# A change to a kernel

A Trainium2 kernel in raw Bass. Each change is traced through the code before it is run; then its result is given, and at the end why.

## The inputs

The reference program's inputs, by name, type and shape:

~~~text
x: float32 [2048, 128]
adj: float32 [2048, 2048]
L0_gnn_W: float32 [128, 128]
L0_gnn_bias: float32 [128]
L0_gnn_b: float32 [1]
L0_ffn_gate_w: float32 [128, 16]
L0_ffn_gate_b: float32 [16]
L0_ffn_w1: float32 [16, 128, 256]
L0_ffn_w2: float32 [16, 128, 256]
L0_ffn_w3: float32 [16, 256, 128]
L1_gnn_W1: float32 [64, 128]
L1_gnn_W2: float32 [64, 64]
L1_gnn_W3: float32 [64, 128]
L1_gnn_U1: float32 [2, 128, 128]
L1_gnn_U2: float32 [2, 128, 128]
L1_gnn_ln_g: float32 [128]
L1_gnn_ln_b: float32 [128]
L1_ffn_Wr: float32 [128, 8]
L1_ffn_br: float32 [8]
L1_ffn_W1: float32 [8, 128, 256]
L1_ffn_b1: float32 [8, 256]
L1_ffn_W2: float32 [8, 256, 128]
L1_ffn_b2: float32 [8, 128]
L1_ffn_gamma: float32 [128]
L1_ffn_beta: float32 [128]
~~~

## The kernel

This version passes the check below. Parts that the changes do not touch are left out, as marked.

~~~python
import math
from contextlib import ExitStack
import concourse.bass as bass
from concourse import mybir
ALU = mybir.AluOpType
ACT = mybir.ActivationFunctionType
F32 = mybir.dt.float32
BF16 = mybir.dt.bfloat16
I32 = mybir.dt.int32
U32 = mybir.dt.uint32
AX_X = mybir.AxisListType.X
P = 128
N = 2048
D = 128
NT = N // P
CH = 512
NC = N // CH
TPC = CH // P
LN_EPS = 1e-5
class Chain:
    def __init__(self, eng, sem):
        self.eng, self.sem, self.base, self.n = eng, sem, 0, 0
    def mark(self, ins):
        ins.then_inc(self.sem, 1)
        self.n += 1
    def sync(self):
        self.eng.wait_ge(self.sem, self.base + self.n)
    def link(self, ins):
        self.mark(ins)
        self.sync()
    def enter(self, i, per):
        self.outer, self.per = self.n, per
        self.base = i * per + self.outer
# ... lines 34 to 36 left out
        self.base, self.n = 0, self.outer + times * self.per
def bcast(ap, shape):
    return ap.to_broadcast(shape)
def build(nc, x, adj, L0_gnn_W, L0_gnn_bias, L0_gnn_b, L0_ffn_gate_w, L0_ffn_gate_b, L0_ffn_w1,
# ... lines 41 to 43 left out
    with ExitStack() as ctx:
        def sb(name, shape, dt=F32):
            return ctx.enter_context(nc.sbuf_tensor(name, shape, dt))
        def sem(name):
            return ctx.enter_context(nc.semaphore(name))
        adjT = sb("adjT", [P, NT, N], BF16)
        big = sb("big", [P, 16384])
        res = sb("res", [P, NT, D])
# ... lines 52 to 57 left out
        rstd = sb("rstd", [P, NT])
        newt = sb("newt", [P, NT])
        ident = sb("ident", [P, P])
        identb = sb("identb", [P, P], BF16)
        ones = sb("ones", [P, P])
        hacc = sb("hacc", [P, NT, D])
        xa2 = sb("xa2", [P, NT, D])
# ... lines 65 to 67 left out
        bank = ctx.enter_context(nc.psum_tensor("bank", [P, 8, CH], F32))
# ... lines 69 to 87 left out
        def inv_std(ch, ts=slice(0, NT)):
            inv_root(ch, rstd[:, ts], var[:, ts], newt[:, ts])
        def mean_var(ch, ts=slice(0, NT), eps=LN_EPS):
# ... lines 91 to 110 left out
        slots_lo, e1, e2, pm, acc, yT, wraw, wT = carve(
# ... lines 112 to 119 left out
        pm = pm.rearrange("p (s n) -> p s n", s=4)
# ... lines 121 to 125 left out
        nmr = sb("nmr", [P, NT])
        v2, y2, t2 = (sb(s, [P, 2, NT]) for s in ("v2", "y2", "t2"))
        ld_w, ld_b, ld_bias = sem("ld_w"), sem("ld_b"), sem("ld_bias")
        ld_x = [sem(f"ld_x{c}") for c in range(NC)]
        adj_ld = [sem(f"adj_ld{k}") for k in range(NS)]
        consts, identities = sem("consts"), sem("identities")
        ach_v, ach_a, ach_p = sem("ach_v"), sem("ach_a"), sem("ach_p")
        wn_ready, nmr_ready, xn_ready, wnT_done, wnT_out, wT_done, wT_out, bias_in = (sem("a_" + s) for s in (
            "wn_ready", "nmr_ready", "xn_ready", "wnT_done", "wnT_out", "wT_done", "wT_out", "bias_in"))
        tr_done, tr_out, s_done, s_free, exp_done, pm_ready, pm_used = (sem("a_" + s) for s in (
            "tr_done", "tr_out", "s_done", "s_free", "exp_done", "pm_ready", "pm_used"))
        acc_done, sum_done, sum_read, yT_out, proj_done, x_done = (sem("a_" + s) for s in (
            "acc_done", "sum_done", "sum_read", "yT_out", "proj_done", "x_done"))
        E, H = L0_ffn_w1.shape[0], L0_ffn_w1.shape[2]
        HC = H // P
        SB = 2 * P
# ... lines 142 to 149 stand in the diff
        xs, yb = (v.rearrange("p (k a d) -> p k a d", k=NB, a=2) for v in (xs, yb))
        xsT = xsT.rearrange("p (k n) -> p k n", k=2)
        sil, gb = (v.rearrange("p (k c n) -> p k c n", k=2, c=HC) for v in (sil, gb))
        small = sb("small", [P, P])
        parts = sb("parts", [P, 3, NT, D], BF16)
        room, at = parts[:, :, :, :].rearrange("p k t d -> p (k t d)").bitcast(F32), [0]
        def part(n):
            at[0] += n
            assert at[0] <= 3 * NT * D // 2
            return room[:, at[0] - n:at[0]]
        xgT, gatew, gateb, upper = part(CH), part(E), part(E), part(P)
        gl = part(NT * E).rearrange("p (t e) -> p t e", t=NT)
# ... lines 162 to 171 stand in the diff
        slotno = part(TPC * E).rearrange("p (t e) -> p t e", t=TPC)
        posf = part(2 * NT).rearrange("p (k t) -> p k t", k=2)
        gsm = part(4 * NT).rearrange("p (k t) -> p k t", k=4)
        iotai, iotaf, first_row = part(MB).bitcast(I32), part(MB), part(E)
        tab = part(8 * E).rearrange("p (k e) -> p k e", k=8)
        rows_m = part(6 * MB).rearrange("p (k m) -> p k m", k=6)
        pos = part(2 * NT).bitcast(U32).rearrange("p (k t) -> p k t", k=2)
        block_e, block_at = part(MB).bitcast(I32), part(MB).bitcast(I32)
# ... lines 180 to 192 stand in the diff
        (ld_g, b_iota, b_upper, ln_ready, xg_ready, xT_done, xT_out, gl_done, l21, e21, oh_ready, rank_done, pos_ready,
         block_ready, at_ready, tail_ready, scattered, rsum_done, rsum_out, rsum_in) = (sem("b_" + v) for v in (
             "ld_g", "iota", "upper", "ln_ready", "xg_ready", "xT_done", "xT_out", "gl_done", "l21", "e21", "oh_ready",
             "rank_done", "pos_ready", "block_ready", "at_ready", "tail_ready", "scattered", "rsum_done", "rsum_out",
             "rsum_in"))
        b_ld, b_xld, b_st = ([sem(f"{v}{k}") for k in range(NB)] for v in ("b_ld", "b_xld", "b_st"))
        b_got = [sem(f"b_got{c}") for c in range(NC)]
        zeros_ready, zeroed = sem("zeros_ready"), sem("zeroed")
        (t_done, t_out, h_done, sil_done, g_ready, d_done, y_out, b_x) = (sem("b_" + v) for v in (
            "t_done", "t_out", "h_done", "sil_done", "g_ready", "d_done", "y_out", "x_done"))
        def pair_of(jp, c):
            return adjT[:, 2 * jp:2 * jp + 2, c * CH:(c + 1) * CH]
        def two(ap):
            return ap.rearrange("p (k n) -> p k n", k=2)
        with nc.Block() as block:
            @block.sync
            def _(sp):
# ... lines 210 to 213 left out
                sp.dma_start(biasb, bcast(L0_gnn_bias.rearrange("(a n) -> a n", a=1), [P, D])).then_inc(ld_bias, 16)
                sp.dma_start(gatew, L0_ffn_gate_w).then_inc(ld_g, 16)
                sp.dma_start(gateb, bcast(L0_ffn_gate_b.rearrange("(a n) -> a n", a=1), [P, E])).then_inc(ld_g, 16)
                def load(m):
                    k = m % NB
                    e = bass.ds(sp.value_load(block_e[0:1, m:m + 1], min_val=0, max_val=E - 1), 1)
                    if m >= NB:
                        sp.wait_ge(d_done, m - NB + 1)
                    sp.dma_start(wb1[:, k, :], L0_ffn_w1[e].rearrange("a p h -> (a p) h")).then_inc(b_ld[k], 16)
# ... lines 223 to 245 stand in the diff
                    c, q = divmod(u, NC)
                    if u >= NS:
                        pool.wait_ge(tr_done, 2 * (u - NS) + 2)
                    pool.dma_start(slot[u % NS], adj[c * CH:(c + 1) * CH, q * CH:(q + 1) * CH].rearrange(
                        "(s p) n -> p s n", p=P)).then_inc(adj_ld[u % NS], 16)
                load(0)
# ... lines 252 to 254 left out
                for m in (ident, identb):
                    nc.gpsimd.affine_select(out=m[:, :], in_=m[:, :], compare_op=ALU.not_equal, fill=1.0, base=0,
                                            pattern=[[-1, P]], channel_multiplier=1).then_inc(identities, 1)
                nc.gpsimd.memset(ones[:, :], 1.0).then_inc(consts, 1)
                nc.gpsimd.memset(onesb[:, :], 1.0).then_inc(consts, 1)
                pool.wait_ge(ld_x[NC - 1], 16)
# ... lines 261 to 267 stand in the diff
                nc.gpsimd.memset(cum[:, 0, :], 0.0).then_inc(b_upper, 1)
                pool.wait_ge(ld_bias, 16)
                pool.wait_ge(wn_ready, NT)
                pool.wait_ge(xn_ready, NT)
                for c in range(NC):
                    ts = slice(c * TPC, (c + 1) * TPC)
                    nc.gpsimd.tensor_tensor(res[:, ts, :], res[:, ts, :], bcast(biasb.unsqueeze(1), [P, TPC, D]),
                                            ALU.add).then_inc(bias_in, 1)
                for u in range(NS, NC * NC):
# ... lines 277 to 305 stand in the diff
                def norms(tiles):
                    ts = slice(tiles.start, tiles.stop)
                    for t in tiles:
                        dve.wait_ge(ld_x[t // TPC], 16)
                        ch.mark(nc.vector.bn_stats(stats[:, t, :], res[:, t, :]))
# ... lines 311 to 317 left out
                    for t in tiles:
                        nc.vector.tensor_scalar(wn[:, t, :], res[:, t, :], mean[:, t:t + 1], y2[:, 1, t:t + 1],
                                                ALU.subtract, ALU.mult).then_inc(wn_ready, 1)
                def add(c, p):
# ... lines 322 to 328 left out
                    elif p > 1:
                        dve.wait_ge(acc_done, c * (NP - 1) + p - 1)
                        nc.vector.tensor_tensor(acc, acc, pm[:, q % 4, :], ALU.add).then_inc(acc_done, 1)
                def invert(c):
                    dve.wait_ge(sum_done, c + 1)
                    nc.vector.reciprocal(rs[:, :], bank[:, 7, 0:TPC]).then_inc(sum_read, 1)
                def settle(c):
# ... lines 336 to 338 left out
                    for i in range(TPC):
                        t = c * TPC + i
                        nc.vector.scalar_tensor_tensor(out=res[:, t, :], in0=bank[:, 4 + c % 2, i * P:(i + 1) * P],
                                                       scalar=rs[:, i:i + 1], in1=res[:, t, :], op0=ALU.mult,
                                                       op1=ALU.add).then_inc(x_done, 1)
                    for i in range(TPC):
                        t = c * TPC + i
                        dve.wait_ge(x_done, t + 1)
                        ch.mark(nc.vector.bn_stats(stats[:, t, :], res[:, t, :]))
                def ln_of(c):
                    ts = slice(c * TPC, (c + 1) * TPC)
                    ch.sync()
                    mean_var(ch, ts)
                def ln_end(c):
                    ts = slice(c * TPC, (c + 1) * TPC)
# ... lines 354 to 369 stand in the diff
                    ch.link(nc.vector.tensor_copy(idx[:, :, ts], i8[:, ts, 0:2].rearrange("p t k -> p k t")))
                    ch.link(nc.vector.tensor_tensor(oh, bcast(idx[:, :, ts].unsqueeze(3), b4),
                                                    bcast(iotaf[:, 0:E].unsqueeze(1).unsqueeze(1), b4), ALU.is_equal))
                    ch.link(nc.vector.tensor_tensor(ohs[:, ts, :], oh[:, 0, :, :], oh[:, 1, :, :], ALU.add))
                    for t in range(ts.start, ts.stop):
                        w = nc.vector.tensor_tensor(cum[:, t + 1, :], cum[:, t, :], ohs[:, t, :], ALU.add)
                        if t == ts.stop - 1:
                            w.then_inc(oh_ready, 1)
# ... lines 378 to 383 stand in the diff
                    dve.wait_ge(rank_done, c + 1)
                    ch.link(nc.vector.tensor_tensor(
                        slotno, bank[:, 7, P:P + TPC * E].rearrange("p (t e) -> p t e", t=TPC),
                        bcast(first_row.unsqueeze(1), [P, TPC, E]), ALU.add))
                    ch.link(nc.vector.tensor_tensor(oh, oh, bcast(slotno.unsqueeze(1), b4), ALU.mult))
                    ch.link(nc.vector.tensor_reduce(posf[:, :, ts], oh, AX_X, ALU.add))
                    nc.vector.tensor_copy(pos[:, :, ts], posf[:, :, ts]).then_inc(pos_ready, 1)
                norms(range(0, TPC))
                norms(range(TPC, NT))
                def take_wnT(c):
                    dve.wait_ge(wnT_done, c + 1)
                    nc.vector.tensor_copy(xnT[:, c * CH:(c + 1) * CH], bank[:, 5, :]).then_inc(wnT_out, 1)
                take_wnT(1)
                take_wnT(2)
                for q in range(NQ):
# ... lines 399 to 404 left out
                    nc.vector.tensor_tensor(two(pm[:, q % 4, :]), two(e2[:, q % EB, :]), pair_of(p, c), ALU.mult
# ... lines 406 to 408 left out
                    if q:
                        add((q - 1) // NP, (q - 1) % NP)
# ... lines 411 to 419 stand in the diff
                        settle(c - 1)
# ... lines 421 to 432 stand in the diff
                settle(NC - 1)
# ... lines 434 to 439 stand in the diff
                cm = cmp_.rearrange("p (m e) -> p m e", m=MB)
                bm = [P, MB, E]
                ch.mark(nc.vector.tensor_scalar(tab[:, STEP_C, 0:MAXB], iotaf[:, 0:MAXB], float(SB), None, ALU.mult))
                ch.link(nc.vector.tensor_copy(tab[:, COUNT, :], bank[:, 7, P + TPC * E:P + (TPC + 1) * E]))
                ch.link(nc.vector.tensor_tensor(tab[:, TAIL, :], tab[:, COUNT, :], first_row, ALU.add))
                nc.vector.tensor_copy(tail_at, tab[:, TAIL, :]).then_inc(tail_ready, 1)
                ch.link(nc.vector.tensor_tensor(cnt3, bcast(tab[:, COUNT, :].unsqueeze(2), [P, E, MAXB]),
# ... lines 447 to 452 left out
                ch.link(nc.vector.tensor_reduce(rows_m[:, BE_, :], cm, AX_X, ALU.add))
                ch.mark(nc.vector.tensor_tensor(cm, cm, bcast(tab[:, BLOCKS, :].unsqueeze(1), bm), ALU.mult))
                nc.vector.tensor_scalar(block_e, rows_m[:, BE_, :], float(E - 1), None, ALU.min).then_inc(block_ready, 1)
                ch.sync()
                ch.link(nc.vector.tensor_reduce(rows_m[:, BS_, :], cm, AX_X, ALU.add))
                ch.link(nc.vector.tensor_tensor(rows_m[:, SLOT_, :], iotaf, rows_m[:, BS_, :], ALU.subtract))
                ch.link(nc.vector.tensor_scalar(rows_m[:, SLOT_, :], rows_m[:, SLOT_, :], float(SB), None, ALU.mult))
# ... lines 460 to 487 stand in the diff
                        dve.wait_ge(d_done, m - 1)
                    nc.vector.tensor_tensor(gb[:, m % 2, :, :], sil[:, m % 2, :, :],
                                            bank[:, 4 + m % 2, :].rearrange("p (c n) -> p c n", c=HC),
# ... lines 491 to 504 stand in the diff
                    tile_stats(ch, res, range(c * TPC, (c + 1) * TPC))
                ch.sync()
            @block.scalar
            def _(act):
                ch = Chain(act, ach_a)
                def xn_of(tiles, k):
                    act.wait_ge(nmr_ready, k)
                    for t in tiles:
                        nc.scalar.activation(xn[:, t, :], res[:, t, :], ACT.Identity, bias=nmr[:, t:t + 1],
                                             scale=y2[:, 0, t:t + 1]).then_inc(xn_ready, 1)
                def take_adjT(q):
                    act.wait_ge(tr_done, q + 1)
                    nc.scalar.activation(pair_of(q % NP, q // NP), two(bankb[:, 6, :]), ACT.Copy
                                         ).then_inc(tr_out, 1)
# ... lines 519 to 526 stand in the diff
                        act.wait_ge(gl_done, c)
                    nc.scalar.activation(xgT, bank[:, 4 + c % 2, :], ACT.Copy).then_inc(xT_out, 1)
                act.dma_start(bs[:, :], bcast(L0_gnn_b.rearrange("(a n) -> a n", a=1), [P, 1])).then_inc(ld_b, 16)
                act.wait_ge(wnT_done, 1)
                nc.scalar.activation(xnT[:, 0:CH], bank[:, 5, :], ACT.Copy).then_inc(wnT_out, 1)
# ... lines 532 to 535 left out
                for q in range(NQ):
# ... lines 537 to 545 left out
                    nc.scalar.activation(e2[:, q % EB, :], e1[:, q % 2, :], ACT.Exp, scale=8.0).then_inc(exp_done, 1)
                    if q + 1 < NQ:
                        take_adjT(q + 1)
                    if q in (0, 1, 2):
                        xn_of(range((q + 1) * TPC, (q + 2) * TPC), 2)
# ... lines 551 to 564 stand in the diff
                for c in range(NC):
# ... lines 566 to 573 stand in the diff
                    act.wait_ge(t_done, m + 1)
# ... lines 575 to 584 stand in the diff
                    nc.scalar.activation(sil[:, m % 2, :, :], bank[:, 2 + m % 2, :].rearrange("p (c n) -> p c n", c=HC),
                                         ACT.Silu).then_inc(sil_done, 1)
            @block.tensor
            def _(pe):
# ... lines 589 to 618 left out
                def gather(q):
# ... lines 620 to 625 left out
                    if p == 0 and c >= 2:
                        pe.wait_ge(x_done, (c - 1) * TPC)
# ... lines 628 to 632 left out
                def finish(c):
                    pe.wait_ge(acc_done, (c + 1) * (NP - 1))
                    if c:
                        pe.wait_ge(pos_ready, c)
                    for t in range(TPC):
                        for k in range(2):
                            mm = nc.tensor.matmul(bank[:, 7, t:t + 1], acc[:, k * CH + t * P:k * CH + (t + 1) * P],
                                                  ones[:, 0:1], start=(k == 0), stop=(k == 1))
# ... lines 641 to 643 left out
                        mm = nc.tensor.matmul(bank[:, 4 + c % 2, t * P:(t + 1) * P], yT[:, t * P:(t + 1) * P], wT,
                                              start=True, stop=True)
                    mm.then_inc(proj_done, 1)
# ... lines 647 to 654 stand in the diff
                        pe.wait_ge(ld_g, 32)
                    pe.wait_ge(xT_out, c + 1)
                    pe.wait_ge(sum_read, c + 1)
                    for i in range(TPC):
                        mm = nc.tensor.matmul(bank[:, 7, (i + 1) * E:(i + 2) * E], xgT[:, i * P:(i + 1) * P], gatew,
                                              start=True, stop=True)
                    mm.then_inc(gl_done, 1)
                def rank(c):
                    last = c == NC - 1
                    if c == 0:
                        pe.wait_ge(b_upper, 2)
# ... lines 666 to 674 left out
                    mm.then_inc(rank_done, 1)
# ... lines 676 to 682 left out
                score(2)
                turn_wn(2)
                for q in range(NQ):
# ... lines 686 to 691 stand in the diff
                        nc.tensor.transpose(bank[:, 5, 0:D], wraw, ident[:, :]).then_inc(wT_done, 1)
                        pe.wait_ge(consts, 2)
                    if q + 2 < NQ:
                        turn_adj(q + 2)
                    gather(q)
                    if q + AHEAD < NQ:
# ... lines 698 to 708 stand in the diff
                gate_logits(NC - 1)
                rank(NC - 1)
                for c in range(NC):
                    for jt in range(NT):
                        mm = nc.tensor.matmul(bank[0:1, c, :], onesb[:, 0:1], adjT[:, jt, c * CH:(c + 1) * CH],
                                              start=(jt == 0), stop=(jt == NT - 1))
                    mm.then_inc(rsum_done, 1)
                for t in range(NT):
                    pe.wait_ge(rsum_out, t // TPC + 1)
                    mm = nc.tensor.matmul(bank[:, 4, t:t + 1], kk[0:1, t * P:(t + 1) * P], ones[0:1, 0:1],
                                          start=True, stop=True)
                mm.then_inc(rsum_done, 1)
                pe.wait_ge(rsum_in, 1)
                def turn(m):
                    pe.wait_ge(b_xld[m % NB], 16 * (m // NB + 1))
# ... lines 724 to 735 stand in the diff
                                                  gb[:, m % 2, c, a * P:(a + 1) * P], wb3[:, m % NB, c, :],
                                                  start=(c == 0), stop=(c == HC - 1))
                    mm.then_inc(d_done, 1)
                turn(0)
                for m in range(MB):
                    if m + 1 < MB:
                        turn(m + 1)
                    pe.wait_ge(t_out, m + 1)
                    pe.wait_ge(b_ld[m % NB], 48 * (m // NB + 1))
# ... lines 745 to 754 left out
        finish_early = sem("finish_early")
        if stop_after == "B":
            with nc.Block() as block:
                @block.sync
                def _(sp):
                    sp.dma_start(out.rearrange("(t p) d -> p t d", p=P), res[:, :, :]).then_inc(finish_early, 16)
# ... lines 761 to 804 left out
        Z = sb("Z", [P, 2, G])
# ... lines 806 to 822 left out
        def names(prefix, *n):
            return [sem(prefix + "_" + x) for x in n]
# ... lines 825 to 838 left out
        HCD = HD // P
# ... lines 840 to 869 left out
        with nc.Block() as block:
            @block.sync
            def _(sp):
# ... lines 873 to 887 left out
                sp.dma_start(b2all.rearrange("p e d -> p (e d)"),
                             bcast(L1_ffn_b2.rearrange("(a e) d -> a (e d)", a=1), [P, ED * D])).then_inc(d_ld, 16)
# ... lines 890 to 894 left out
                sp.dma_start(brb, bcast(L1_ffn_br.rearrange("(a n) -> a n", a=1), [P, ED])).then_inc(d_ld, 16)
                for c in range(NC):
                    sp.wait_ge(d_out, c + 1)
                    sp.dma_start(out.rearrange("(t p) d -> p t d", p=P)[:, c * TPC:(c + 1) * TPC, :],
                                 res[:, c * TPC:(c + 1) * TPC, :]).then_inc(d_store, 16)
                sp.wait_ge(d_store, 16 * NC)
            @block.gpsimd
            def _(pool):
# ... lines 903 to 910 left out
                for t in range(NT):
                    nc.gpsimd.tensor_tensor(res[:, t, :], res[:, t, :], lnb[:, :], ALU.add).then_inc(c_resb, 1)
# ... lines 913 to 958 left out
            def _(dve):
# ... lines 960 to 989 left out
                def split():
                    dve.wait_ge(split_p, 1)
                    nc.vector.tensor_tensor(r3(xfT), h[:, :, :], parts[:, 0, :, :], ALU.subtract).then_inc(split_r, 1)
# ... lines 993 to 1074 left out
                def group(n, g):
# ... lines 1076 to 1183 left out
                    nc.vector.reciprocal(fsc[:, b, :], S(EM)).then_inc(f_ready, 1)
# ... lines 1185 to 1193 left out
                nc.vector.tensor_copy(xnT[:, N - CH:N - GW], bank[:, LAST[0], 0:GW]).then_inc(c_xT_v, 1)
                dve.wait_ge(c_kk, n * NC + NC)
                nc.vector.tensor_copy(kk[:, N - CH:N - GW], bank[:, LAST[0], 0:GW]).then_inc(c_kk_v, 1)
# ... lines 1197 to 1259 left out
                def two_norms(ts):
# ... lines 1261 to 1276 left out
                    for t in tiles:
                        nc.vector.tensor_scalar(h[:, t, :], res[:, t, :], mean[:, t:t + 1], rstd[:, t:t + 1],
                                                ALU.subtract, ALU.mult).then_inc(d_xn, 1)
# ... lines 1280 to 1286 left out
                nc.vector.tensor_scalar(meanb, ones[:, :], one[15], 1.0 / N, ALU.mult, ALU.mult).then_inc(d_meanb, 1)
# ... lines 1288 to 1306 left out
                nc.vector.tensor_tensor(one[6], r8[:, M8, 1:2], r8[:, M8, 0:1], ALU.subtract).then_inc(d_top, 1)
# ... lines 1308 to 1331 left out
                for c in range(NC):
# ... lines 1333 to 1347 left out
                    nc.vector.tensor_tensor(res[:, ts, :], res[:, ts, :], y[:, ts, :], ALU.add).then_inc(d_out, 1)
                dve.wait_ge(d_out, NC)
            @block.scalar
            def _(act):
                act.wait_ge(c_wt, 1)
                nc.scalar.activation(wkk[:, :].rearrange("p (r k) -> p r k", r=2),
                                     bcast(bank[:, 4, 0:DA].unsqueeze(1), [P, 2, DA]), ACT.Copy).then_inc(c_wt_out, 1)
# ... lines 1355 to 1360 left out
                nc.scalar.activation(wqq[:, :].rearrange("p (r k) -> p r k", r=2),
                                     bcast(bank[:, 6, 0:DA].unsqueeze(1), [P, 2, DA]), ACT.Copy).then_inc(c_wt_out, 1)
# ... lines 1363 to 1379 left out
                def exp(n, g, s):
# ... lines 1381 to 1386 left out
                    nc.scalar.activation(prob[:, b, s, :], bank[:, 0:4, :].rearrange("p b n -> p (b n)"), ACT.Exp,
                                         bias=negm[:, b, s:s + 1], accum_out=Z[:, b, s:s + 1]).then_inc(p_ready, 1)
# ... lines 1389 to 1447 left out
                nc.scalar.activation(xnT[:, N - GW:N], bank[:, LAST[1], 0:GW], ACT.Copy).then_inc(c_xT_a, 1)
                act.wait_ge(c_kk, NC + NC + 1)
                nc.scalar.activation(kk[:, N - GW:N], bank[:, LAST[1], 0:GW], ACT.Copy).then_inc(c_kk_a, 1)
# ... lines 1451 to 1488 left out
                nc.scalar.activation(one[7], one[6], ACT.Exp).then_inc(d_e21, 1)
                act.wait_ge(d_w1, 4)
                for c in range(NC):
                    for u in range(2 * HCD):
# ... lines 1493 to 1496 left out
                        nc.scalar.activation(hid[:, c % 2, u, :], bank[:, v % 4, :], ACT.Gelu,
                                             bias=db1[:, u // HCD, u % HCD:u % HCD + 1]).then_inc(d_hid, 1)
            @block.tensor
            def _(pe):
                pe.wait_ge(c_ld, 16 * (3 + 2 * STEPS))
                nc.tensor.transpose(bank[:, 4, 0:DA], raw[0:DA, :], ident[0:DA, 0:DA]).then_inc(c_wt, 1)
                nc.tensor.transpose(bank[0:DA, 5, 0:DA], raw2[0:DA, 0:DA], ident[0:DA, 0:DA]).then_inc(c_wt, 1)
# ... lines 1504 to 1702 left out
                def up(c):
                    for u in range(2 * HCD):
# ... lines 1705 to 1707 left out
                        nc.tensor.matmul(bank[:, v % 4, :], dw1[:, u // HCD, (u % HCD) * P:(u % HCD + 1) * P],
                                         xnT[:, c * CH:(c + 1) * CH], start=True, stop=True).then_inc(d_h, 1)
# ... lines 1710 to 1738 left out
~~~

## The check

Each version is built for the chip and then run in the instruction-level simulator with its race detector on. The run must end, and the outputs must be finite and agree with the reference within bounds. A version can fail by a data race, a semaphore race, a deadlock, NaN or inf, wrong values, a read of memory that it has not written, or a refusal by the build. The simulator fills memory that was never written with NaN and refuses most reads of bytes that still belong to an earlier tile.

## Change 1, to the kernel above

~~~diff
--- before.py
+++ after.py
@@ -142,8 +142,9 @@
         MB = (2 * N + E * (SB - 1)) // SB
         MAXB = N // SB
         NB = 4
+        W = D + 4
         (wb1, wb2, wb3, xs, xsT, sil, gb, yb) = carve(
-            NB * H, NB * H, NB * HC * D, NB * SB, 2 * SB, 2 * HC * SB, 2 * HC * SB, NB * SB)
+            NB * H, NB * H, NB * HC * D, NB * 2 * W, 2 * SB, 2 * HC * SB, 2 * HC * SB, NB * SB)
         yg = big[:, 16384 - 2 * NT * D:16384].rearrange("p (k t d) -> p k t d", k=2, t=NT)
         wb1, wb2 = (v.rearrange("p (k h) -> p k h", k=NB) for v in (wb1, wb2))
         wb3 = wb3.rearrange("p (k c d) -> p k c d", k=NB, c=HC)
@@ -162,10 +163,8 @@
         m8 = part(NT * 8).rearrange("p (t e) -> p t e", t=NT)
         i8 = part(NT * 8).bitcast(U32).rearrange("p (t e) -> p t e", t=NT)
         idx = part(2 * NT).rearrange("p (k t) -> p k t", k=2)
-        oh_all = pm[:, 0, 0:2 * NT * E].rearrange("p (k t e) -> p k t e", k=2, t=NT)
-        shift = part(2 * NT).rearrange("p (k t) -> p k t", k=2)
-        got_at = part(2 * NT).bitcast(U32).rearrange("p (k t) -> p k t", k=2)
-        got_ready = sem("b_got_ready")
+        csum_done, tail_set, payload, dest_ready = (sem("b_" + v) for v in ("csum_done", "tail_set", "payload",
+                                                                           "dest_ready"))
         oh = part(2 * TPC * E).rearrange("p (k t e) -> p k t e", k=2, t=TPC)
         ohs = part(NT * E).rearrange("p (t e) -> p t e", t=NT)
         cum = part((NT + 1) * E).rearrange("p (t e) -> p t e", t=NT + 1)
@@ -180,13 +179,22 @@
         tail_at = part(E).bitcast(I32)
         cmp_ = acc[:, 0:MB * E]
         cnt3 = yT[:, 0:E * MAXB].rearrange("p (e j) -> p e j", e=E)
-        xg = xa2
+        (TOK, E0, W0, DW) = range(D, W)
+        xg = xa2[:, :, :].rearrange("p t d -> p (t d)")[:, 0:2 * TPC * W].rearrange("p (t d) -> p t d", t=2 * TPC)
         REG = N + SB
-        xs_dram = nc.dram_tensor("xs_scratch", (E * REG + SB, D), F32).ap()
-        ys_dram = nc.dram_tensor("ys_scratch", (MB * SB, D), F32).ap()
-        zeros = hacc[:, 0:2, :].rearrange("p t d -> p (t d)")
+        xs_dram = nc.dram_tensor("xs_scratch", (E * REG + SB, W), F32).ap()
+        ys_dram = nc.dram_tensor("ys_scratch", (2 * N + MB * SB, D), F32).ap()
+        tail = hacc[:, :, :].rearrange("p t d -> p (t d)")[:, 0:2 * W]
+        tail3 = tail.rearrange("p (a d) -> p a d", a=2)
+        csum, glb = part(E), part(TPC * E).rearrange("p (t e) -> p t e", t=TPC)
+        toki, tokf = part(NT).bitcast(I32), part(NT)
+        trashi = part(2).bitcast(I32)
+        dest = part(2 * MB).bitcast(U32).rearrange("p (m a) -> p m a", m=MB)
+        k1, t1, dest0 = (part(4).rearrange("p (k a) -> p k a", k=2) for _ in range(3))
+        w_ready = sem("b_w_ready")
+        wy = part(2 * NB).rearrange("p (k a) -> p k a", k=NB)
         def zero_rows(eng, at_):
-            return eng.dma_start(xs_dram[at_, :].rearrange("(p a) d -> p (a d)", p=P), zeros)
+            return eng.dma_start(xs_dram[at_, :].rearrange("(p a) d -> p (a d)", p=P), tail)
         def zero_tail(eng, e):
             at_ = eng.value_load(tail_at[0:1, e:e + 1], min_val=0, max_val=E * REG - SB)
             zero_rows(eng, bass.ds(at_, SB)).then_inc(zeroed, 16)
@@ -223,23 +231,23 @@
                     sp.dma_start(wb2[:, k, :], L0_ffn_w2[e].rearrange("a p h -> (a p) h")).then_inc(b_ld[k], 16)
                     sp.dma_start(wb3[:, k, :, :], L0_ffn_w3[e].rearrange("a (c p) d -> (a p) c d", p=P)
                                  ).then_inc(b_ld[k], 16)
-                def store(m):
-                    sp.wait_ge(y_out, m + 1)
-                    sp.dma_start(ys_dram[m * SB:(m + 1) * SB, :].rearrange("(p a) d -> p a d", p=P), yb[:, m % NB, :, :]
-                                 ).then_inc(b_st[m % NB], 16)
-                sp.wait_ge(zeros_ready, 1)
+                sp.wait_ge(tail_set, 1)
                 sp.wait_ge(adj_ld[NS - 1], 16 * (NC * NC // NS))
                 zero_rows(sp, slice(E * REG, E * REG + SB)).then_inc(zeroed, 16)
                 sp.wait_ge(tail_ready, 1)
                 for e in range(0, E, 2):
                     zero_tail(sp, e)
-                sp.wait_ge(block_ready, 1)
-                for m in range(MB):
+                    if e == 2:
+                        sp.wait_ge(block_ready, 1)
+                        load(0)
+                for m in range(1, MB):
                     load(m)
-                    if m >= NB:
-                        store(m - NB)
-                for m in range(MB - NB, MB):
-                    store(m)
+                for k in range(NB):
+                    sp.wait_ge(b_st[k], 32 * ((MB - 1 - k) // NB + 1))
+                for c in range(NC):
+                    for k in range(2):
+                        rows = ys_dram[k * N + c * CH:k * N + (c + 1) * CH, :].rearrange("(t p) d -> p t d", p=P)
+                        sp.dma_start(yg[:, k, c * TPC:(c + 1) * TPC, :], rows).then_inc(b_got[c], 16)
             @block.gpsimd
             def _(pool):
                 def load(u):
@@ -261,7 +269,9 @@
                 for u in range(1, NS):
                     load(u)
                 nc.gpsimd.iota(iotai, pattern=[[1, MB]], base=0, channel_multiplier=0).then_inc(b_iota, 1)
-                nc.gpsimd.memset(zeros, 0.0).then_inc(zeros_ready, 1)
+                nc.gpsimd.iota(toki, pattern=[[P, NT]], base=0, channel_multiplier=1).then_inc(b_iota, 1)
+                nc.gpsimd.iota(trashi, pattern=[[1, 2]], base=N, channel_multiplier=2).then_inc(b_iota, 1)
+                nc.gpsimd.memset(tail, 0.0).then_inc(zeros_ready, 1)
                 pool.wait_ge(consts, 2)
                 nc.gpsimd.affine_select(out=upper, in_=ones[:, :], compare_op=ALU.is_gt, fill=0.0, base=0,
                                         pattern=[[1, P]], channel_multiplier=-1).then_inc(b_upper, 1)
@@ -277,29 +287,18 @@
                     load(u)
                 for c in range(NC):
                     pool.wait_ge(pos_ready, c + 1)
+                    pool.wait_ge(payload, c + 1)
                     pool.wait_ge(xg_ready, (c + 1) * TPC)
                     for t in range(c * TPC, (c + 1) * TPC):
                         for k in range(2):
-                            pool.indirect_dma_start(xs_dram, bass.IndirectOffsetOnAxis(pos[:, k, t:t + 1], 0), xg[:, t, :],
-                                                    None).then_inc(scattered, 16)
-                pool.wait_ge(at_ready, 1)
-                pool.wait_ge(scattered, 2 * NT * 16)
-                pool.wait_ge(zeroed, 16 * (E + 1))
+                            pool.indirect_dma_start(xs_dram, bass.IndirectOffsetOnAxis(pos[:, k, t:t + 1], 0),
+                                                    xg[:, t % (2 * TPC), :], None).then_inc(scattered, 16)
                 for m in range(MB):
-                    at_ = bass.ds(pool.value_load(block_at[0:1, m:m + 1], min_val=0, max_val=E * REG), SB)
-                    if m >= NB:
-                        pool.wait_ge(t_done, m - NB + 1)
-                    pool.dma_start(xs[:, m % NB, :, :], xs_dram[at_, :].rearrange("(p a) d -> p a d", p=P)
-                                   ).then_inc(b_xld[m % NB], 16)
-                for k in range(NB):
-                    pool.wait_ge(b_st[k], 16 * ((MB - 1 - k) // NB + 1))
-                pool.wait_ge(got_ready, 1)
-                for c in range(NC):
-                    for t in range(c * TPC, (c + 1) * TPC):
-                        for k in range(2):
-                            pool.indirect_dma_start(yg[:, k, t, :], None, ys_dram,
-                                                    bass.IndirectOffsetOnAxis(got_at[:, k, t:t + 1], 0)
-                                                    ).then_inc(b_got[c], 16)
+                    pool.wait_ge(y_out, 2 * m + 2)
+                    pool.wait_ge(dest_ready, m + 1)
+                    for a in range(2):
+                        pool.indirect_dma_start(ys_dram, bass.IndirectOffsetOnAxis(dest[:, m, a:a + 1], 0),
+                                                yb[:, m % NB, a, :], None).then_inc(b_st[m % NB], 16)
             @block.vector
             def _(dve):
                 ch = Chain(dve, ach_v)
@@ -354,16 +353,25 @@
                     inv_std(ch, ts)
                     nc.vector.scalar_tensor_tensor(out=nmr[:, ts], in0=mean[:, ts], scalar=-1.0, in1=rstd[:, ts],
                                                    op0=ALU.mult, op1=ALU.mult).then_inc(ln_ready, 1)
+                    dve.wait_ge(ln_ready, c + 1)
+                    for i in range(TPC):
+                        ch.mark(nc.vector.scalar_tensor_tensor(out=glb[:, i, :], in0=csum, scalar=nmr[:, c * TPC + i:c * TPC + i + 1],
+                                                               in1=gateb, op0=ALU.mult, op1=ALU.add))
                 def gate(c):
                     ts = slice(c * TPC, (c + 1) * TPC)
                     b4 = [P, 2, TPC, E]
                     dve.wait_ge(gl_done, c + 1)
-                    ch.link(nc.vector.tensor_tensor(
-                        gl[:, ts, :], bank[:, 7, E:E + TPC * E].rearrange("p (t e) -> p t e", t=TPC),
-                        bcast(gateb.unsqueeze(1), [P, TPC, E]), ALU.add))
+                    ch.sync()
+                    for i in range(TPC):
+                        t = c * TPC + i
+                        ch.mark(nc.vector.scalar_tensor_tensor(
+                            out=gl[:, t, :], in0=bank[:, 7, (i + 1) * E:(i + 2) * E], scalar=rstd[:, t:t + 1],
+                            in1=glb[:, i, :], op0=ALU.mult, op1=ALU.add))
+                    ch.sync()
                     for t in range(ts.start, ts.stop):
                         ch.mark(nc.vector.max(m8[:, t, :], gl[:, t, :]))
                     ch.sync()
+                    nc.vector.tensor_tensor(gsm[:, 0, ts], m8[:, ts, 1], m8[:, ts, 0], ALU.subtract).then_inc(l21, 1)
                     for t in range(ts.start, ts.stop):
                         ch.mark(nc.vector.max_index(i8[:, t, :], m8[:, t, :], gl[:, t, :]))
                     ch.sync()
@@ -378,6 +386,18 @@
                             dve.wait_ge(oh_ready, c + 1)
                         else:
                             ch.link(w)
+                def pay(c):
+                    ts = slice(c * TPC, (c + 1) * TPC)
+                    rows = xg[:, (c % 2) * TPC:(c % 2 + 1) * TPC, :]
+                    if c >= 2:
+                        dve.wait_ge(scattered, 16 * 2 * TPC * (c - 1))
+                    ch.mark(nc.vector.tensor_copy(rows[:, :, TOK], tokf[:, ts]))
+                    ch.mark(nc.vector.tensor_copy(rows[:, :, E0], idx[:, 0, ts]))
+                    dve.wait_ge(e21, c + 1)
+                    ch.link(nc.vector.tensor_scalar(gsm[:, 2, ts], gsm[:, 1, ts], 1.0, None, ALU.add))
+                    ch.link(nc.vector.reciprocal(rows[:, :, W0], gsm[:, 2, ts]))
+                    nc.vector.scalar_tensor_tensor(out=rows[:, :, DW], in0=gsm[:, 1, ts], scalar=-1.0, in1=rows[:, :, W0],
+                                                   op0=ALU.add, op1=ALU.mult).then_inc(payload, 1)
                 def place(c):
                     ts = slice(c * TPC, (c + 1) * TPC)
                     b4 = [P, 2, TPC, E]
@@ -411,9 +431,18 @@
                     if q == 4:
                         dve.wait_ge(wT_done, 1)
                         nc.vector.tensor_copy(wT, bank[:, 5, 0:D]).then_inc(wT_out, 1)
-                        dve.wait_ge(b_iota, 1)
+                        dve.wait_ge(b_iota, 3)
+                        dve.wait_ge(zeros_ready, 1)
+                        ch.mark(nc.vector.tensor_copy(tokf, toki))
+                        ch.mark(nc.vector.tensor_copy(tail3[:, :, TOK], trashi))
                         ch.link(nc.vector.tensor_copy(iotaf, iotai))
-                        ch.mark(nc.vector.tensor_scalar(first_row, iotaf[:, 0:E], float(REG), None, ALU.mult))
+                        ch.link(nc.vector.tensor_scalar(first_row, iotaf[:, 0:E], float(REG), None, ALU.mult))
+                        nc.vector.memset(tail3[:, :, E0], -1.0).then_inc(tail_set, 1)
+                    if q == 6:
+                        dve.wait_ge(ld_g, 32)
+                        dve.wait_ge(b_upper, 2)
+                        dve.wait_ge(csum_done, 1)
+                        ch.link(nc.vector.tensor_copy(csum, bank[:, 7, 0:E]))
                     if c and p == 1:
                         invert(c - 1)
                     if c and p == 2:
@@ -421,12 +450,11 @@
                         ln_of(c - 1)
                     if c and p == 3:
                         ln_end(c - 1)
-                    if c == 1 and p == 4:
-                        dve.wait_ge(ld_g, 32)
-                        dve.wait_ge(b_upper, 2)
+                    if c and p == 4:
+                        gate(c - 1)
+                    if c and p == 5:
+                        pay(c - 1)
                     if c and p == 6:
-                        gate(c - 1)
-                    if c and p == 7:
                         place(c - 1)
                 add(NC - 1, NP - 1)
                 invert(NC - 1)
@@ -434,6 +462,7 @@
                 ln_of(NC - 1)
                 ln_end(NC - 1)
                 gate(NC - 1)
+                pay(NC - 1)
                 place(NC - 1)
                 (COUNT, BLOCKS, LAST_, STEP_C, TAIL, SHIFT) = range(6)
                 (SLOT_, BE_, BS_, AT_) = range(4)
@@ -460,28 +489,27 @@
                 ch.link(nc.vector.scalar_tensor_tensor(out=rows_m[:, AT_, :], in0=rows_m[:, BE_, :], scalar=float(REG),
                                                        in1=rows_m[:, SLOT_, :], op0=ALU.mult, op1=ALU.add))
                 nc.vector.tensor_scalar(block_at, rows_m[:, AT_, :], float(E * REG), None, ALU.min).then_inc(at_ready, 1)
-                ba = [P, 2, NT, E]
-                ch.link(nc.vector.tensor_tensor(tab[:, SHIFT, :], tab[:, LAST_, :], tab[:, BLOCKS, :], ALU.subtract))
-                ch.link(nc.vector.scalar_tensor_tensor(out=tab[:, SHIFT, :], in0=tab[:, SHIFT, :], scalar=float(SB),
-                                                       in1=first_row, op0=ALU.mult, op1=ALU.subtract))
-                ch.link(nc.vector.tensor_tensor(oh_all, bcast(idx.unsqueeze(3), ba),
-                                                bcast(iotaf[:, 0:E].unsqueeze(1).unsqueeze(1), ba), ALU.is_equal))
-                ch.link(nc.vector.tensor_tensor(oh_all, oh_all, bcast(tab[:, SHIFT, :].unsqueeze(1).unsqueeze(1), ba),
-                                                ALU.mult))
-                ch.link(nc.vector.tensor_reduce(shift, oh_all, AX_X, ALU.add))
-                ch.link(nc.vector.tensor_tensor(shift, shift, posf, ALU.add))
-                nc.vector.tensor_copy(got_at, shift).then_inc(got_ready, 1)
-                nc.vector.tensor_tensor(gsm[:, 0, :], m8[:, :, 1], m8[:, :, 0], ALU.subtract).then_inc(l21, 1)
-                dve.wait_ge(e21, 1)
-                ch.link(nc.vector.tensor_scalar(gsm[:, 2, :], gsm[:, 1, :], 1.0, None, ALU.add))
-                ch.link(nc.vector.reciprocal(gsm[:, 2, :], gsm[:, 2, :]))
-                ch.link(nc.vector.tensor_tensor(gsm[:, 3, :], gsm[:, 1, :], gsm[:, 2, :], ALU.mult))
+                def target(m):
+                    k, v = m % NB, xs[:, m % NB, :, :]
+                    dve.wait_ge(b_xld[k], 16 * (m // NB + 1))
+                    ch.mark(nc.vector.tensor_scalar(k1[:, m % 2, :], v[:, :, E0], rows_m[:, BE_, m:m + 1], None,
+                                                    ALU.not_equal))
+                    ch.link(nc.vector.tensor_scalar(t1[:, m % 2, :], v[:, :, E0], 0.0, float(SB * m), ALU.is_lt, ALU.mult))
+                    ch.mark(nc.vector.scalar_tensor_tensor(out=dest0[:, m % 2, :], in0=k1[:, m % 2, :], scalar=float(N),
+                                                           in1=v[:, :, TOK], op0=ALU.mult, op1=ALU.add))
+                    ch.link(nc.vector.tensor_tensor(wy[:, k, :], k1[:, m % 2, :], v[:, :, DW], ALU.mult))
+                    nc.vector.tensor_tensor(dest[:, m, :], dest0[:, m % 2, :], t1[:, m % 2, :], ALU.add
+                                            ).then_inc(dest_ready, 1)
+                    nc.vector.tensor_tensor(wy[:, k, :], wy[:, k, :], v[:, :, W0], ALU.add).then_inc(w_ready, 1)
                 def take_y(m):
                     dve.wait_ge(d_done, m + 1)
+                    dve.wait_ge(w_ready, m + 1)
                     if m >= NB:
-                        dve.wait_ge(b_st[m % NB], 16 * (m // NB))
-                    nc.vector.tensor_copy(yb[:, m % NB, :, :], bank[:, 6 + m % 2, 0:SB].rearrange("p (a d) -> p a d", a=2)
-                                          ).then_inc(y_out, 1)
+                        dve.wait_ge(b_st[m % NB], 32 * (m // NB))
+                    for a in range(2):
+                        nc.vector.tensor_scalar(yb[:, m % NB, a, :], bank[:, 6 + m % 2, a * P:(a + 1) * P],
+                                                wy[:, m % NB, a:a + 1], None, ALU.mult).then_inc(y_out, 1)
+                target(0)
                 for m in range(MB):
                     dve.wait_ge(sil_done, m + 1)
                     if m >= 2:
@@ -491,14 +519,12 @@
                                             ALU.mult).then_inc(g_ready, 1)
                     if m:
                         take_y(m - 1)
+                    if m + 1 < MB:
+                        target(m + 1)
                 take_y(MB - 1)
                 for c in range(NC):
-                    dve.wait_ge(b_got[c], 2 * TPC * 16)
+                    dve.wait_ge(b_got[c], 32)
                     ts = slice(c * TPC, (c + 1) * TPC)
-                    for k in range(2):
-                        ch.mark(nc.vector.tensor_tensor(yg[:, k, ts, :], yg[:, k, ts, :],
-                                                        bcast(gsm[:, 2 + k, ts].unsqueeze(2), [P, TPC, D]), ALU.mult))
-                    ch.sync()
                     ch.link(nc.vector.tensor_tensor(yg[:, 0, ts, :], yg[:, 0, ts, :], yg[:, 1, ts, :], ALU.add))
                     nc.vector.tensor_tensor(res[:, ts, :], res[:, ts, :], yg[:, 0, ts, :], ALU.add).then_inc(b_x, 1)
                     dve.wait_ge(b_x, c + 1)
@@ -519,8 +545,14 @@
                 def xg_of(c):
                     act.wait_ge(ln_ready, c + 1)
                     for t in range(c * TPC, (c + 1) * TPC):
-                        nc.scalar.activation(xg[:, t, :], res[:, t, :], ACT.Identity, bias=nmr[:, t:t + 1],
+                        if c >= 2:
+                            act.wait_ge(scattered, 16 * 2 * TPC * (c - 1))
+                        nc.scalar.activation(xg[:, t % (2 * TPC), 0:D], res[:, t, :], ACT.Identity, bias=nmr[:, t:t + 1],
                                              scale=rstd[:, t:t + 1]).then_inc(xg_ready, 1)
+                def exp_of(c):
+                    ts = slice(c * TPC, (c + 1) * TPC)
+                    act.wait_ge(l21, c + 1)
+                    nc.scalar.activation(gsm[:, 1, ts], gsm[:, 0, ts], ACT.Exp).then_inc(e21, 1)
                 def take_xgT(c):
                     act.wait_ge(xT_done, c + 1)
                     if c:
@@ -551,14 +583,17 @@
                     if p == 0 and c:
                         act.wait_ge(pm_used, q)
                         nc.scalar.activation(yT, bank[:, 4 + (c - 1) % 2, :], ACT.Copy).then_inc(yT_out, 1)
+                    if c and p == 3:
+                        take_xgT(c - 1)
                     if c and p == 4:
                         xg_of(c - 1)
                     if c and p == 5:
-                        take_xgT(c - 1)
+                        exp_of(c - 1)
                 act.wait_ge(pm_used, NQ)
                 nc.scalar.activation(yT, bank[:, 4 + (NC - 1) % 2, :], ACT.Copy).then_inc(yT_out, 1)
+                take_xgT(NC - 1)
                 xg_of(NC - 1)
-                take_xgT(NC - 1)
+                exp_of(NC - 1)
                 act.wait_ge(tail_ready, 1)
                 for e in range(1, E, 2):
                     zero_tail(act, e)
@@ -566,8 +601,6 @@
                     act.wait_ge(rsum_done, c + 1)
                     nc.scalar.activation(kk[0:1, c * CH:(c + 1) * CH], bank[0:1, c, :], ACT.Copy
                                          ).then_inc(rsum_out, 1)
-                act.wait_ge(l21, 1)
-                nc.scalar.activation(gsm[:, 1, :], gsm[:, 0, :], ACT.Exp).then_inc(e21, 1)
                 act.wait_ge(rsum_done, NC + 1)
                 nc.scalar.activation(rowsum[:, :], bank[:, 4, 0:NT], ACT.Copy).then_inc(rsum_in, 1)
                 def take_xT(m):
@@ -575,10 +608,24 @@
                     if m >= 2:
                         act.wait_ge(h_done, m - 1)
                     nc.scalar.activation(xsT[:, m % 2, :], bank[:, m % 2, 0:SB], ACT.Copy).then_inc(t_out, 1)
+                def load_x(m):
+                    at_ = bass.ds(act.value_load(block_at[0:1, m:m + 1], min_val=0, max_val=E * REG), SB)
+                    if m >= NB:
+                        act.wait_ge(t_done, m - NB + 1)
+                        act.wait_ge(w_ready, m - NB + 1)
+                    act.dma_start(xs[:, m % NB, :, :], xs_dram[at_, :].rearrange("(p a) d -> p a d", p=P)
+                                  ).then_inc(b_xld[m % NB], 16)
+                act.wait_ge(at_ready, 1)
+                act.wait_ge(scattered, 2 * NT * 16)
+                act.wait_ge(zeroed, 16 * (E + 1))
+                for m in range(NB):
+                    load_x(m)
                 take_xT(0)
                 for m in range(MB):
                     if m + 1 < MB:
                         take_xT(m + 1)
+                    if m and m + NB - 1 < MB:
+                        load_x(m + NB - 1)
                     act.wait_ge(h_done, m + 1)
                     if m >= 2:
                         act.wait_ge(g_ready, m - 1)
@@ -647,8 +694,8 @@
                 def turn_x(c):
                     for i in range(TPC):
                         t = c * TPC + i
-                        pe.wait_ge(xg_ready, t + 1)
-                        mm = nc.tensor.transpose(bank[:, 4 + c % 2, i * P:(i + 1) * P], xg[:, t, :], ident[:, :])
+                        pe.wait_ge(x_done, c * TPC + TPC)
+                        mm = nc.tensor.transpose(bank[:, 4 + c % 2, i * P:(i + 1) * P], res[:, t, :], ident[:, :])
                     mm.then_inc(xT_done, 1)
                 def gate_logits(c):
                     if c == 0:
@@ -686,6 +733,10 @@
                     c, p = divmod(q, NP)
                     if q == 1:
                         turn_wn(3)
+                    if q == 5:
+                        pe.wait_ge(ld_g, 32)
+                        pe.wait_ge(consts, 2)
+                        nc.tensor.matmul(bank[:, 7, 0:E], ones[:, :], gatew, start=True, stop=True).then_inc(csum_done, 1)
                     if q == 3:
                         pe.wait_ge(ld_w, 16)
                         pe.wait_ge(wnT_out, NC)
@@ -698,11 +749,11 @@
                         score(q + AHEAD)
                     if c and p == 0:
                         finish(c - 1)
-                    if c and p == 4:
+                    if c and p == 2:
                         turn_x(c - 1)
+                    if c and p == 3:
+                        gate_logits(c - 1)
                     if c and p == 5:
-                        gate_logits(c - 1)
-                    if c and p == 6:
                         rank(c - 1)
                 finish(NC - 1)
                 turn_x(NC - 1)
@@ -724,12 +775,12 @@
                     if m >= 2:
                         pe.wait_ge(t_out, m - 1)
                     for a in range(2):
-                        mm = nc.tensor.transpose(bank[:, m % 2, a * P:(a + 1) * P], xs[:, m % NB, a, :], ident[:, :])
+                        mm = nc.tensor.transpose(bank[:, m % 2, a * P:(a + 1) * P], xs[:, m % NB, a, 0:D], ident[:, :])
                     mm.then_inc(t_done, 1)
                 def down(m):
                     pe.wait_ge(g_ready, m + 1)
                     if m >= 2:
-                        pe.wait_ge(y_out, m - 1)
+                        pe.wait_ge(y_out, 2 * m - 2)
                     for a in range(2):
                         for c in range(HC):
                             mm = nc.tensor.matmul(bank[:, 6 + m % 2, a * P:(a + 1) * P],
~~~

### Trace

1. Hunks in order.
 - Lines 142: `W = D + 4`, `xs` widens to `NB * 2 * W`.
 - Lines 162: `oh_all`, `shift`, `got_at` go; semaphores `csum_done`, `tail_set`, `payload`, `dest_ready` arrive.
 - Lines 180: `xg` becomes an 8-tile ring in `xa2`; `xs_dram` rows are W wide; `ys_dram` grows; `tail` replaces `zeros` in `hacc`; small parts added.
 - SP: `store` removed, `load(0)` moved between tail writes, `yg` loaded plainly on `b_got`.
 - Pool: two iotas, scatter from `t % (2 * TPC)`, a scatter of `yb` on `b_st`.
 - DVE: `glb`, reworked `gate`, `pay`, `csum`, `target`, weighted `take_y`.
 - ACT: `xg_of` with `scattered` waits, `exp_of`, `load_x`.
 - PE: transposes `res`, column-sum matmul in bank 7, earlier gate stages, `y_out` counts doubled.

2. Space in `big`. `bank[:, 2 + m % 2, :]` holds HC×256 in 512 columns, so HC is 2 and H is 256. The second carve then takes 1024+1024+1024+1056+512+1024+1024+1024 = 7712 floats, and `yg` begins at 12288. `xs` splits as k=4, a=2, d=132. This closes. The ring needs 8×132 = 1056 floats of the 2048 in `xa2`.

3. Tail rows. Does `tail` hold all its values before SP copies it? Pool's memset increments `zeros_ready`, DVE waits for it and for `b_iota` 3, marks the TOK copy, links twice, then runs the E0 memset with `tail_set`. TOK has completed by that link, and `sp.wait_ge(tail_set, 1)` covers E0. Closed; any other users of `hacc` during this block would be in lines left out.

4. Destination arithmetic. A live row gives `k1*N + token`: 0..N-1 for the first expert, N..2N-1 for the second. A tail row has E0 = -1, so k1 is 1 and the row is N + (N+2p+a) + 256·m. Its largest value is 2N + 256·MB - 1, the last row of `ys_dram`. Weights are W0, or W0 + (e-1)·W0 = e·W0; tail weights are 0. The indices are distinct within each scatter, as the Trainium skill requires for an indirect scatter.

5. Gate algebra. `csum` is ones.T @ `gatew`; logits become rstd·(res@gatew) + nmr·csum + gateb, equal to normalising first. PE writes `csum` at q=5 into bank 7 columns 0:E, and DVE copies it at q=6 after `csum_done`. The next printed bank 7 write, `finish(0)`, waits for `acc_done`, whose later increments follow that copy on DVE. Closed.

6. Could the new stage order block? For chunk c-1: `settle` runs at p=2 on DVE and raises `x_done`; PE `turn_x` at p=2 waits for it. ACT takes the transpose at p=3, and PE forms logits at p=3. DVE `gate` is at p=4, ACT `exp_of` and DVE `pay` at p=5, PE `rank` at p=5, DVE `place` at p=6. PE has already issued `turn_adj(q + 2)`, `gather(q)` and `score(q + AHEAD)` before its stage in the same trip. No wait among the printed ones points back.

7. `b_st` and `xs` slots. Each m adds 2×16 to `b_st[m % NB]`. For m=4, `take_y` waits for 32, and Pool scatters m=4 only after `y_out` 10, which follows that wait; so no later increment can reach the count early. `load_x(4)` waits for `t_done` 1 and `w_ready` 1; `w_ready` comes after the link covering the reads of TOK, E0 and DW. `b_xld` is thereby ordered too.

8. Ring reuse in `xg`. Chunks 0 and 2 share ring tiles 0..3, chunks 1 and 3 share 4..7. The new guards are, in `pay`, `if c >= 2:` then `dve.wait_ge(scattered, 16 * 2 * TPC * (c - 1))`, and in `xg_of`, `act.wait_ge(scattered, 16 * 2 * TPC * (c - 1))`. With TPC=4, c=2 waits for 128 and c=3 for 256.
 Every scatter, of every chunk, increments the one semaphore `scattered` by 16. Chunk 0 issues 8 of them, total 128.

9. Can chunk 1's scatters add to `scattered` before chunk 0's are complete? Pool's conditions for chunk 1 are `pos_ready` 2, `payload` 2 and `xg_ready` 8. None of them contains a wait on `scattered`, since the guards apply only at c>=2. Pool issues chunk 0's eight scatters and continues to chunk 1's eight without waiting for completion.
 `pay(1)` and `place(1)` precede `pay(2)` on DVE, so when `pay(2)` waits for 128, chunk 1 may be fully issued. The semaphore may then hold, for example, 7×16 from chunk 0 plus 16 from a chunk 1 scatter, or partial counts of both.

10. Does a queue rule put chunk 0's increments first? The scatters share Pool's queue, but the Trainium skill says nothing orders DMAs across the 16 engines, and warns of exactly this: with two DMAs in flight on one semaphore, early engine completions of the later one can fill the count for the earlier. So 128 does not prove that chunk 0 has been read. ACT's write of `xg[:, 0..3, 0:D]` and DVE's write of TOK..DW for chunk 2 lack a proof against chunk 0's reads. The same holds at 256 for chunk 3, since chunk 2 may be issued after its own payload while chunk 1 is still pending.

11. The former code waited only for the full `2 * NT * 16`, with no later increment possible; that wait, now on ACT, stays sound. Compare `adj_ld` and `b_ld`, kept per slot. `b_got[c]` takes two loads and waits for 32, which is complete. `zeroed` is awaited at its total E+1. The suspicion of step 8 therefore stands alone.

12. Remaining operands. `target` uses SBUF scalars and tensors on DVE; `take_y` has one PSUM input and an SBUF scalar. `indirect_dma_start` is on Pool, and plain loads are on SP and ACT. Nothing is refused by the printed rules.

13. Weighing. Arithmetic, sizes and stage order hold. The fault is the partial wait on `scattered`, which increments of different chunks can meet. It is present in the dependence structure at c=2, before any result is compared, and the buffer overwrite it leaves open is its consequence. The forecast is a semaphore race; the residual doubt is whether the detector grants one Pool queue an ordered completion.

Verdict before the run: it fails with a semaphore race (chance of passing: 20 in 100).

### Result

The version failed with a semaphore race.

~~~text
SemaphoreRace: Activation (I-2783) waits for semaphore $162 b_scattered >= 128, which can be met by Pool (I-769) (incremented it to 16), Pool (I-772) (incremented it to 32), Pool (I-775) (incremented it to 48), Pool (I-778) (incremented it to 64), Pool (I-781) (incremented it to 80), Pool (I-784) (incremented it to 96), Pool (I-787) (incremented it to 112), Pool (I-790) (incremented it to 128) and also by Pool (I-796) (incremented it to 144), Pool (I-799) (incremented it to 160), Pool (I-802) (incremented it to 176), Pool (I-805) (incremented it to 192), Pool (I-808) (incremented it to 208), Pool (I-811) (incremented it to 224), Pool (I-814) (incremented it to 240), Pool (I-817) (incremented it to 256): on hardware the wait may pass after either.
~~~

## Trying a fix

Steps 8 to 10 found it. Activation's wait is the one in `xg_of(2)`: `b_scattered` >= 128. I-769 to I-790 are chunk 0's eight scatters, I-796 to I-817 chunk 1's. `pay(2)`, and both waits for 256, slip alike. Each ring half needs its own count.

~~~diff
--- before.py
+++ after.py
@@ -200,8 +200,9 @@
             zero_rows(eng, bass.ds(at_, SB)).then_inc(zeroed, 16)
         (ld_g, b_iota, b_upper, ln_ready, xg_ready, xT_done, xT_out, gl_done, l21, e21, oh_ready, rank_done, pos_ready,
-         block_ready, at_ready, tail_ready, scattered, rsum_done, rsum_out, rsum_in) = (sem("b_" + v) for v in (
+         block_ready, at_ready, tail_ready, rsum_done, rsum_out, rsum_in) = (sem("b_" + v) for v in (
              "ld_g", "iota", "upper", "ln_ready", "xg_ready", "xT_done", "xT_out", "gl_done", "l21", "e21", "oh_ready",
-             "rank_done", "pos_ready", "block_ready", "at_ready", "tail_ready", "scattered", "rsum_done", "rsum_out",
+             "rank_done", "pos_ready", "block_ready", "at_ready", "tail_ready", "rsum_done", "rsum_out",
              "rsum_in"))
+        scattered = [sem(f"b_scattered{k}") for k in range(2)]
         b_ld, b_xld, b_st = ([sem(f"{v}{k}") for k in range(NB)] for v in ("b_ld", "b_xld", "b_st"))
         b_got = [sem(f"b_got{c}") for c in range(NC)]
@@ -293,5 +294,5 @@
                         for k in range(2):
                             pool.indirect_dma_start(xs_dram, bass.IndirectOffsetOnAxis(pos[:, k, t:t + 1], 0),
-                                                    xg[:, t % (2 * TPC), :], None).then_inc(scattered, 16)
+                                                    xg[:, t % (2 * TPC), :], None).then_inc(scattered[c % 2], 16)
                 for m in range(MB):
                     pool.wait_ge(y_out, 2 * m + 2)
@@ -391,5 +392,5 @@
                     rows = xg[:, (c % 2) * TPC:(c % 2 + 1) * TPC, :]
                     if c >= 2:
-                        dve.wait_ge(scattered, 16 * 2 * TPC * (c - 1))
+                        dve.wait_ge(scattered[c % 2], 16 * 2 * TPC * (c // 2))
                     ch.mark(nc.vector.tensor_copy(rows[:, :, TOK], tokf[:, ts]))
                     ch.mark(nc.vector.tensor_copy(rows[:, :, E0], idx[:, 0, ts]))
@@ -547,5 +548,5 @@
                     for t in range(c * TPC, (c + 1) * TPC):
                         if c >= 2:
-                            act.wait_ge(scattered, 16 * 2 * TPC * (c - 1))
+                            act.wait_ge(scattered[c % 2], 16 * 2 * TPC * (c // 2))
                         nc.scalar.activation(xg[:, t % (2 * TPC), 0:D], res[:, t, :], ACT.Identity, bias=nmr[:, t:t + 1],
                                              scale=rstd[:, t:t + 1]).then_inc(xg_ready, 1)
@@ -617,5 +618,6 @@
                                   ).then_inc(b_xld[m % NB], 16)
                 act.wait_ge(at_ready, 1)
-                act.wait_ge(scattered, 2 * NT * 16)
+                for k in range(2):
+                    act.wait_ge(scattered[k], NT * 16)
                 act.wait_ge(zeroed, 16 * (E + 1))
                 for m in range(NB):
~~~

Chunks 2 and 3 each wait for 128 on their half's semaphore. Their own scatters need `payload` and `xg_ready` raised after those waits, so no later increment can meet them. Each half totals 16 scatters, or 256, which is `NT * 16`. One more semaphore is used in all. The other printed partial waits, on `b_st`, `b_xld` and `b_ld`, are ordered. The main doubt is a second fault that the first hid, in left-out lines or in the new row payload. Chance of passing: 80 in 100.

The patched version passed the check.

The pass confirms that, with one semaphore per ring half, the check finds neither this race nor a second fault; the patched version was not run on a chip. The patch cures the fault: each partial wait can be met only by the chunk that last used its half. Chunk 1's scatters may still overlap chunk 0's. It gives up no part of the change and costs one more semaphore.

## Why change 1 failed

The rule that decides the case is in the Trainium skill's DMA page: two DMAs in flight on one semaphore can satisfy a wait early, because engines finish independently. Where a wait counts DMA completions, an increment that it did not count is safe only when ordered after the wait or after the counted increments.

Before the change `xg` was all of `xa2`, one tile per `t`, so no tile was reused and only the total was awaited.

A chip could be harmed: chunk 2's row writes could replace ring tiles that chunk 0 is still reading (not run).

The trace in hindsight. The forecast was right. Steps 8 and 9 decided it, and they hold; step 10 then ruled out queue order as a rescue. The result settles step 13's doubt about whether the detector grants one Pool queue an ordered completion: for the count of this wait it does not. The DVE wait and the c=3 case of step 10 are not in the message, though the patched version covers both. Steps 3 and 6 were limited to printed lines; the patched version's pass shows no fault there.

To carry over. When a wait takes a partial count of a semaphore, as a guard on the reuse of a ring does, check that every increment that it does not count is ordered after the wait or after the increments that it counts. If one is ordered after neither, a count of DMA completions does not identify which group finished.
